# A change to a kernel

A Trainium2 kernel in raw Bass. Each change is traced through the code before it is run; then its result is given, and at the end why.

## The inputs

From the reference program:

~~~python
kernel_name = 'mk_conv_preact_d2_conv_nchw256_51a3bc'
~~~

The reference program's inputs, by name, type and shape:

~~~text
x: float32 [8, 256, 28, 28]
L0_conv_w_p1: float32 [18, 256, 3, 3]
L0_conv_b_p1: float32 [18]
L0_conv_w_m1: float32 [9, 256, 3, 3]
L0_conv_b_m1: float32 [9]
L0_conv_w_c1: float32 [1024, 256, 3, 3]
L0_conv_w_p2: float32 [18, 1024, 3, 3]
L0_conv_b_p2: float32 [18]
L0_conv_w_m2: float32 [9, 1024, 3, 3]
L0_conv_b_m2: float32 [9]
L0_conv_w_c2: float32 [256, 1024, 3, 3]
L1_conv_Wq: float32 [256, 256]
L1_conv_Wk: float32 [256, 256]
L1_conv_Wv: float32 [256, 256]
L1_conv_Wout: float32 [256, 768]
L1_conv_bout: float32 [256]
~~~

## The kernel

This version passes the check below. Parts that the changes do not touch are left out, as marked.

~~~python
from contextlib import ExitStack
import numpy as np
import concourse.bass as bass
from concourse import mybir
ALU = mybir.AluOpType
ACT = mybir.ActivationFunctionType
F32 = mybir.dt.float32
F16 = mybir.dt.float16
I32 = mybir.dt.int32
AX = mybir.AxisListType
ABSMAX = bass.bass_isa.ReduceOp.absmax
B, C, HID, S = 8, 256, 1024, 28
PIX = S * S
TAPS = 9
OFF = 3 * TAPS
RB = 4
BP = RB * S
NB = S // RB
JW = TAPS * BP
# ... lines 20 to 24 left out
HALF = PIX // 2
FAR = 2.999
GN_EPS = 1e-5
HEADS, HD = 8, 32
WINDOWS = (1, 2, 4)
VW = 2 * HD + 1
Q_UP, S_DOWN, V_UP, O_UP = 2.0 ** 15, 2.0 ** -20, 2.0 ** 8, 2.0 ** 10
NORM_EPS = 1e-6 * Q_UP * Q_UP * S_DOWN * V_UP
W_SLOTS, W_SLOT = 18, 1024
# ... lines 34 to 40 left out
def constants():
# ... lines 42 to 53 left out
    masks = np.zeros((BP, len(WINDOWS), 2 * NB - 1, RB, S), np.float16)
# ... lines 55 to 66 left out
def since(count):
    return count + START
# ... lines 69 to 78 left out
def three_passes(pe, out, lhs, rhs, start, stop):
    for i, (a, b) in enumerate(LO_HI):
        mm = pe.matmul(out, lhs(a), rhs(b), start=start and i == 0, stop=stop and i == 2,
# ... lines 82 to 130 left out
def offset_conv_pe(pe, ps, w, xp, tiles):
    steps = [(kt, n, a, b) for kt in range(tiles) for n in range(TAPS) for a, b in LO_HI]
    for half in range(2):
        for i, (kt, n, a, b) in enumerate(steps):
            g = i % 4
            top = n // 3 + half * (S // 2)
            mm = pe.matmul(ps[32 * g:32 * g + 32, half, 0:HALF], w(kt, n, a),
# ... lines 138 to 173 left out
    to = to.rearrange("r (k q) -> k r q", q=BP)
# ... lines 175 to 201 left out
        def sb(name, shape, dt=F32):
            return ctx.enter_context(nc.sbuf_tensor(name, shape, dt))
# ... lines 204 to 216 left out
class Weights:
# ... lines 218 to 241 left out
    def split_low(self, dve, inv, k):
        for c in range(W_SLOTS):
            dve.wait_ge(k.s_whi, since(c + 1))
            dve.scalar_tensor_tensor(self.half(c, 1), self.words(c + 1), inv, self.half(c, 0),
                                     ALU.mult, ALU.subtract).then_inc(k.s_wlo, 1)
def largest_weight_pool(pool, maxes, most, k):
    pool.wait_ge(k.s_wmax, since(W_SLOTS + 1))
    pool.partition_all_reduce(most[:], maxes[:, W_SLOTS:W_SLOTS + 1], 128, ABSMAX
                              ).then_inc(k.s_wmax, 1)
def offset_weights_dve(dve, wo32, wo, maxes2, most2, osc, kept, k, p, m, extra=None):
# ... lines 252 to 261 left out
    dve.scalar_tensor_tensor(osc[:, 1:2], kept.rows[:, 1:2], kept.scale_of(m, OFF), osc[:, 0:1],
                             ALU.mult, ALU.add).then_inc(k.s_osc, 1)
    dve.wait_ge(k.s_osc, since(2))
    if extra is not None:
        dve.tensor_scalar(osc[:, 1:2], osc[:, 1:2], extra, None, ALU.mult).then_inc(k.s_osc, 1)
    dve.wait_ge(k.s_wohi, since(2))
    for a, z, name in ((0, 2 * TAPS, p), (2 * TAPS, OFF, m)):
        dve.scalar_tensor_tensor(wo[:, 1, :, a:z], wo32[:, :, a:z], kept.inv_of(name),
                                 wo[:, 0, :, a:z], ALU.mult, ALU.subtract).then_inc(k.s_wolo, 1)
def offset_weights_pool(pool, maxes2, most2, k):
    pool.wait_ge(k.s_womax, since(2))
    pool.partition_all_reduce(most2[:], maxes2[:], 128, ABSMAX).then_inc(k.s_womax, 1)
# ... lines 274 to 282 left out
def stage_norm(nc, kept, wts, x, w1, woff1, boff1, consts, xT_d, pos_d):
    with ExitStack() as c:
        def sb(name, shape, dt=F32):
            return c.enter_context(nc.sbuf_tensor("n_" + name, shape, dt))
# ... lines 287 to 296 left out
        maxes, most = sb("maxes", [128, W_SLOTS + 1]), sb("most", [128, 1])
# ... lines 298 to 316 left out
        block = stage_block(nc, c)
        @block.sync
        def _(sp):
            for t, name in ((kept.grp, "grp"), (kept.ident, "ident"), (kept.sel, "sel"),
                            (kept.negq, "negq"), (kept.rows, "rows"), (p0n, "p0n")):
                sp.dma_start(t[:], consts[name]).then_inc(k.s_const, 16)
            sp.dma_start(bo[:], boff1).then_inc(k.s_const, 16)
            sp.dma_start(wo32[:], woff1).then_inc(k.s_wo, 16)
            for b in range(B):
                sp.dma_start(xs[:, :, b, :], x[b].rearrange("(k p) i j -> p k (i j)", p=128)
                             ).then_inc(s_img[b], 16)
            wts.load(sp, w1, k)
            with sp.Fori(0, B) as b:
                sp.wait_ge(k.s_xthi, since(len(TWOS) * (b + 1)))
                sp.wait_ge(k.s_xtlo, since(len(TWOS) * (b + 1)))
                sp.dma_start(xT_d[b], xt[:].rearrange("p t h c -> p (t h c)")).then_inc(k.s_xtout, 16)
                store_positions_sp(sp, b, pos_d[b], pos, msk, k)
            sp.wait_ge(k.s_xtout, since(16 * B))
            sp.wait_ge(k.s_posout, since(32 * B))
        @block.gpsimd
        def _(pool):
            pool.memset(wo[:], 0.0).then_inc(k.s_zero, 1)
            pool.memset(xp[:], 0.0).then_inc(k.s_zero, 1)
            pool.memset(reach[:], 0.0).then_inc(k.s_zero, 1)
            offset_weights_pool(pool, maxes2, most2, k)
            far_flag_pool(pool, reach, k)
            largest_weight_pool(pool, maxes, most, k)
        @block.vector
        def _(dve):
            dve.wait_ge(k.s_const, since(16 * 7))
# ... lines 347 to 349 left out
            with dve.Fori(0, B) as b:
# ... lines 351 to 366 left out
                for i, ts in enumerate(TWOS):
                    dve.wait_ge(k.s_xthi, since(len(TWOS) * b + i + 1))
                    dve.tensor_tensor(xt[:, ts, 1, :], two(psT, i, ts), xt[:, ts, 0, :],
                                      ALU.subtract).then_inc(k.s_xtlo, 1)
# ... lines 371 to 373 left out
            dve.wait_ge(k.s_wmax, since(W_SLOTS + 2))
# ... lines 375 to 377 left out
        def _(act):
            offset_weights_act(act, wo32, wo, kept, k, "p1", "m1")
            gn_statistics_act(act, gn, k)
            act.wait_ge(k.s_zero, since(3))
            act.wait_ge(k.s_const, since(16 * 7))
            act.wait_ge(k.s_osc, since(2))
            with act.Fori(0, B) as b:
                act.wait_ge(k.s_conv, since(b))
                for ct in range(CT):
                    act.wait_ge(k.s_xn, since(CT * b + ct + 1))
                    act.activation(xp[:, ct, 0, 1:1 + S, 1:1 + S],
                                   xn[:, ct, :].rearrange("p (i j) -> p i j", j=S), ACT.Copy
                                   ).then_inc(k.s_xphi, 1)
                act.wait_ge(k.s_xtout, since(16 * b))
                for i, ts in enumerate(TWOS):
                    act.wait_ge(k.s_tr, since(len(TWOS) * b + i + 1))
                    act.activation(xt[:, ts, 0, :], two(psT, i, ts), ACT.Copy).then_inc(k.s_xthi, 1)
                offsets_act(act, b, psA, psB, quarters, osc[:, 1:2], bo, offs, msk, k)
            wts.split_high(act, kept.inv_of("w1"), k)
        @block.tensor
        def _(pe):
            pe.wait_ge(k.s_const, since(16 * 7))
            gn_statistics_pe(pe, kept.grp, gn, k)
            pe.wait_ge(k.s_wolo, since(2))
            with pe.Fori(0, B) as b:
                pe.wait_ge(k.s_xn, since(CT * (b + 1)))
                pe.wait_ge(k.s_xtlo, since(len(TWOS) * b))
                for t in range(NB):
                    for ct in range(CT):
                        mm = pe.transpose(psT[:, t // 2, (t % 2) * C + ct * 128:
                                              (t % 2) * C + (ct + 1) * 128],
                                          xn[:, ct, t * BP:(t + 1) * BP], kept.ident[:])
                    if t % 2 or t == NB - 1:
                        mm.then_inc(k.s_tr, 1)
                pe.wait_ge(k.s_xplo, since(CT * (b + 1)))
                pe.wait_ge(k.s_quarters, since(2 * b))
                offset_conv_pe(pe, psA, lambda kt, n, h: wo[:, h, kt * TAPS + n, :],
                               lambda kt, h: xp[:, kt, h], CT).then_inc(k.s_conv, 1)
                sum_quarters_pe(pe, b, psB, kept.sel, quarters, k)
# ... lines 417 to 428 left out
def earlier(b, n, slots, per_image):
    return per_image * b + max(0, n - slots + 1)
def wait_both(sp, first, second):
    for _, count in (first, second):
# ... lines 433 to 436 left out
class Sampler:
    def __init__(self, nc, c, stage, kept, plan, pos_slots, g_at, g_free):
        def sb(name, shape, dt=F32):
            return c.enter_context(nc.sbuf_tensor(f"{stage}_{name}", shape, dt))
# ... lines 441 to 456 left out
    def load(self, sp, b, n, pos_d):
# ... lines 458 to 460 left out
        wait_both(sp, (k.s_col, earlier(b, n, 2, L)), (k.s_drow, rows_used))
# ... lines 462 to 466 left out
    def landed(self, eng, sems, b, m):
        L, slots = len(self.plan.loads), len(sems)
        in_slot = len(range(m % slots, L, slots))
        eng.wait_ge(sems[m % slots], since(16 * (in_slot * b + m // slots + 1)))
# ... lines 471 to 496 left out
    def dve(self, dve, b, upto):
# ... lines 498 to 500 left out
        for n in range(start, upto):
            t, m = p.pairs[n][1], p.load_of[n]
            if p.first[m] == n:
# ... lines 504 to 507 left out
                dve.tensor_tensor(self.col[:, m % self.slots, :], self.dcol[:],
                                  self.cm[:, m % 2, 1, :], ALU.mult).then_inc(k.s_col, 1)
# ... lines 510 to 523 left out
        (hi, shape), (lo, _) = self.g_at(n, 0), self.g_at(n, 1)
# ... lines 525 to 535 left out
def stage_layer1(nc, kept, wts, xT_d, pos_d, h_d):
    with ExitStack() as c:
        def sb(name, shape, dt=F32):
            return c.enter_context(nc.sbuf_tensor("l_" + name, shape, dt))
# ... lines 540 to 557 left out
        smp = Sampler(nc, c, "l", kept, None, 2, g_at, None)
        smp.g_free = lambda act, b, n: act.wait_ge(k.s_pair, since(earlier(b, n, GS, len(smp.plan.pairs))))
        block = stage_block(nc, c)
# ... lines 561 to 564 left out
        def sample_block(pe, b, plan, r):
            pairs = plan.of_unit(r)
            for n in pairs:
                pe.wait_ge(smp.k.s_glo, since(len(plan.pairs) * b + n + 1))
                t = plan.pairs[n][1]
                for ct in range(CT):
                    for h in range(2):
                        if n == pairs[0]:
                            pe.wait_ge(k.s_xolo, since(4 * NB * b + max(0, 4 * (r - 1) + 2 * ct + h + 1)))
                        mm = three_passes(pe, ps_x[:, 2 * ct + h, 0:JW // 2],
# ... lines 575 to 577 left out
                        if n == pairs[-1] and 2 * ct + h < 3:
                            mm.then_inc(k.s_xo, 1)
                mm.then_inc(k.s_pair, 1)
        @block.sync
        def _(sp):
            def store_h(b, i):
                sp.wait_ge(k.s_h, since(HT * (2 * b + i + 1)))
                for j, r in enumerate(GROUPS[i]):
                    sp.dma_start(h_d[b, r], hb[:, j].rearrange("p m q -> p (m q)")
                                 ).then_inc(k.s_hout, 16)
            def image(b, first):
                for r in range(NB):
                    if r == 2:
                        if not first:
                            store_h(b - 1, 1)
                        sp.wait_ge(k.s_pair, since(len(smp.plan.pairs) * b))
                        sp.dma_start(xt[:].rearrange("p t h c -> p (t h c)"), xT_d[b]
                                     ).then_inc(k.s_xtin, 16)
                    if r == GROUPS[1][0] + 1:
                        store_h(b, 0)
                    smp.load(sp, b, r, pos_d)
            def emit(band):
                start(band)
                image(0, True)
                with sp.Fori(1, B) as b:
                    image(b, False)
                store_h(B - 1, 1)
                sp.wait_ge(k.s_hout, since(16 * NB * B))
            both_bands(sp, kept, 0, emit)
        @block.scalar
        def _(act):
# ... lines 609 to 638 left out
        def _(dve):
# ... lines 640 to 667 left out
        def _(pe):
            def emit(band):
                start(band)
                plan = smp.plan
                with pe.Fori(0, B) as b:
                    pe.wait_ge(k.s_xtin, since(16 * (b + 1)))
                    for i, rs in enumerate(GROUPS):
                        for r in rs:
                            sample_block(pe, b, plan, r)
                        pe.wait_ge(k.s_xolo, since(4 * (NB * b + rs[-1] + 1)))
                        for m in range(HT):
                            pe.wait_ge(k.s_h, since(earlier(2 * b + i, m, 4, HT)))
                            for kt in range(CT * TAPS):
                                ct, n = divmod(kt, TAPS)
                                mm = three_passes(
                                    pe, ps_h[:, m % 4, 0:len(rs) * BP],
                                    lambda a: wts.half(kt, a)[:, m * 128:(m + 1) * 128],
                                    lambda a: xo[:, ct, a, 0:len(rs), n * BP:(n + 1) * BP],
                                    kt == 0, kt == CT * TAPS - 1)
                            mm.then_inc(k.s_conv, 1)
            both_bands(pe, kept, 0, emit)
def stage_offsets2(nc, kept, wts, w2, woff2, boff2, consts, h_d, pos_d):
    with ExitStack() as c:
        def sb(name, shape, dt=F32):
            return c.enter_context(nc.sbuf_tensor("o_" + name, shape, dt))
# ... lines 693 to 699 left out
        maxes, most = sb("maxes", [128, W_SLOTS + 1]), sb("most", [128, 1])
# ... lines 701 to 716 left out
        block = stage_block(nc, c)
# ... lines 718 to 734 left out
        def _(sp):
            sp.dma_start(p0n[:], consts["p0n"]).then_inc(k.s_const, 16)
            sp.dma_start(bo[:], boff2).then_inc(k.s_const, 16)
            sp.dma_start(wo32[:], woff2).then_inc(k.s_wo, 16)
            def load(bb, i):
                for n in range(NB * i, NB * (i + 1)):
                    sp.wait_ge(k.s_hplo, since(earlier(bb, n, HS, ROUND)))
                    sp.dma_start(hs[:, n % HS].rearrange("p m q -> p (m q)"),
                                 h_d[bb * 2 + i, n % NB]).then_inc(s_hin[n % HS], 16)
            by_image(sp, load, lambda b: store_positions_sp(sp, b, pos_d[b], pos, msk, k))
            wts.load(sp, w2, k)
            sp.wait_ge(k.s_posout, since(32 * B))
        @block.gpsimd
        def _(pool):
            pool.memset(wo[:], 0.0).then_inc(k.s_zero, 1)
            pool.partition_all_reduce(kept.hmax[:, 1:2], kept.hmax[:, 0:1], 128, ABSMAX
                                      ).then_inc(k.s_hall, 1)
            pool.memset(hp[:], 0.0).then_inc(k.s_zero, 1)
            pool.memset(reach[:], 0.0).then_inc(k.s_zero, 1)
            offset_weights_pool(pool, maxes2, most2, k)
            far_flag_pool(pool, reach, k)
            largest_weight_pool(pool, maxes, most, k)
        @block.vector
        def _(dve):
            dve.wait_ge(k.s_hall, since(1))
            power_of_two(dve, k.s_hscale, kept.hmax[:, 1:2], kept.scale_of("h"), kept.inv_of("h"))
            dve.wait_ge(k.s_const, since(16 * 2))
            offset_weights_dve(dve, wo32, wo, maxes2, most2, osc, kept, k, "p2", "m2",
                               kept.scale_of("h", OFF))
            dve.wait_ge(k.s_zero, since(3))
            def split(bb, i):
                for t in range(NB):
                    n = NB * i + t
                    dve.wait_ge(s_hin[n % HS], since(16 * (USES[n % HS] * bb + n // HS + 1)))
                    dve.tensor_scalar(hs[:, n % HS], hs[:, n % HS], kept.inv_of("h"), None,
                                      ALU.mult).then_inc(k.s_hs, 1)
                    dve.wait_ge(k.s_hphi, since(ROUND * bb + n + 1))
                    for m in range(HT):
                        ins = dve.tensor_tensor(inner(1, i, t)[:, m], as_rows(n % HS)[:, m],
                                                inner(0, i, t)[:, m], ALU.subtract)
                    ins.then_inc(k.s_hplo, 1)
            by_image(dve, split, lambda b: positions_dve(dve, b, offs, p0n, pos, reach, k))
            far_flag_dve(dve, reach, kept.rows, kept.far[:, 1:2], k)
            wts.largest(dve, maxes, k)
            dve.wait_ge(k.s_wmax, since(W_SLOTS + 2))
            power_of_two(dve, k.s_wscale, most[:], kept.scale_of("w2"), kept.inv_of("w2"))
            wts.split_low(dve, kept.inv_of("w2"), k)
        @block.scalar
        def _(act):
            offset_weights_act(act, wo32, wo, kept, k, "p2", "m2")
            act.wait_ge(k.s_zero, since(3))
            act.wait_ge(k.s_const, since(16 * 2))
            act.wait_ge(k.s_osc, since(3))
            def split(bb, i):
                if not (isinstance(bb, int) and bb == 0):
                    act.wait_ge(k.s_conv, since(2 * bb + i - 1))
                for t in range(NB):
                    n = NB * i + t
                    act.wait_ge(k.s_hs, since(ROUND * bb + n + 1))
                    for m in range(HT):
                        ins = act.activation(inner(0, i, t)[:, m], as_rows(n % HS)[:, m], ACT.Copy)
                    ins.then_inc(k.s_hphi, 1)
            by_image(act, split, lambda b: offsets_act(act, b, psA, psB, quarters, osc[:, 1:2], bo,
                                                       offs, msk, k))
            wts.split_high(act, kept.inv_of("w2"), k)
        @block.tensor
        def _(pe):
            pe.wait_ge(k.s_wolo, since(2))
            with pe.Fori(0, B // 2) as bb:
                for i in range(2):
                    b = 2 * bb + i
                    pe.wait_ge(k.s_hplo, since(NB * (b + 1)))
                    pe.wait_ge(k.s_quarters, since(2 * b))
                    offset_conv_pe(pe, psA, lambda kt, n, h: wo[:, h, kt * TAPS + n, :],
                                   lambda kt, h: hp[:, i, kt, h], HT).then_inc(k.s_conv, 1)
                    sum_quarters_pe(pe, b, psB, kept.sel, quarters, k)
def stage_layer2(nc, kept, wts, h_d, pos_d, x, x1_d):
    with ExitStack() as c:
        def sb(name, shape, dt=F32):
            return c.enter_context(nc.sbuf_tensor("m_" + name, shape, dt))
# ... lines 815 to 819 left out
        YS = 4
# ... lines 821 to 842 left out
        def g_at(n, h):
            u, _, r = smp.plan.pairs[n]
            at = (r - now["units"][u][1][0]) * BP
            return g[:, u % 2, h, :, at:at + BP], lambda v: v.rearrange("p (k q) -> p k q", q=BP)
        def g_free(act, b, n):
            u = smp.plan.pairs[n][0]
            act.wait_ge(k.s_unit, since(earlier(b, u, 2, len(now["units"]))))
        smp = Sampler(nc, c, "m", kept, None, 4, g_at, g_free)
        block = stage_block(nc, c)
# ... lines 852 to 854 left out
        def pieces(u):
            rs = now["units"][u][1]
# ... lines 857 to 863 left out
        def _(sp):
# ... lines 865 to 867 left out
            def emit(band):
                start(band)
                U = len(now["units"])
                def image(b, first):
                    done = 0
                    for u in range(U):
                        sp.wait_ge(k.s_hhlo, since(earlier(b, u, 2, U)))
# ... lines 875 to 892 left out
        def hin(eng, b, u, U):
            eng.wait_ge(s_hin[u % 2], since(16 * (len(range(u % 2, U, 2)) * b + u // 2 + 1)))
        def used(eng, b, y, U):
            n = y - YS
            if n < 0:
                eng.wait_ge(k.s_unit, since(U * b))
            elif n % NY == NY - 1:
                eng.wait_ge(k.s_unit, since(U * b + n // NY + 1))
            else:
                eng.wait_ge(k.s_out, since((NY - 1) * (U * b + n // NY) + n % NY + 1))
        @block.scalar
        def _(act):
            def emit(band):
                start(band)
                U = len(now["units"])
                def split(b, u):
                    hin(act, b, u, U)
                    act.wait_ge(k.s_y, since(NY * earlier(b, u, 2, U)))
                    act.activation(hh[:, u % 2, 0].rearrange("p m q -> p (m q)"), hs[:, u % 2],
                                   ACT.Copy, scale=kept.inv_of("h")).then_inc(k.s_hhhi, 1)
                with act.Fori(0, B) as b:
                    split(b, 0)
                    smp.act(act, b, smp.plan.of_unit(0)[-1] + 1)
                    for u in range(U):
                        ahead = smp.plan.of_unit(u + 1) if u + 1 < U else []
                        for j, (n0, nt) in enumerate(YC):
# ... lines 919 to 921 left out
                            act.activation(ys[:, y % YS, 0, 0:nt * C], ps_y[:, y % YS, 0:nt * C],
                                           ACT.Copy).then_inc(k.s_yhi, 1)
# ... lines 924 to 930 left out
        def _(dve):
# ... lines 932 to 934 left out
            def emit(band):
                start(band)
                U = len(now["units"])
                def split(b, u):
                    dve.wait_ge(k.s_hhhi, since(U * b + u + 1))
                    dve.scalar_tensor_tensor(hh[:, u % 2, 1].rearrange("p m q -> p (m q)"),
                                             hs[:, u % 2], kept.inv_of("h"),
                                             hh[:, u % 2, 0].rearrange("p m q -> p (m q)"),
                                             ALU.mult, ALU.subtract).then_inc(k.s_hhlo, 1)
                with dve.Fori(0, B) as b:
                    split(b, 0)
                    smp.dve(dve, b, smp.plan.of_unit(0)[-1] + 1)
                    for u in range(U):
                        ahead = smp.plan.of_unit(u + 1) if u + 1 < U else []
                        for j, (n0, nt) in enumerate(YC):
# ... lines 950 to 956 left out
                            if ahead and 1 <= j <= len(ahead):
                                smp.dve(dve, b, ahead[j - 1] + 1)
                    smp.dves = 0
                    dve.wait_ge(k.s_unit, since(U * (b + 1)))
                    dve.wait_ge(k.s_xin, since(16 * (b + 1)))
                    for mt in range(CT):
                        for i, grp in enumerate(GROUPS):
                            w = len(grp) * BP
                            into = xr[:, mt, grp[0] * BP:grp[0] * BP + w]
                            dve.scalar_tensor_tensor(into, ps_o[:, 2 * mt + i, 0:w], sw[:, 0:1],
                                                     into, ALU.mult, ALU.add).then_inc(k.s_fin, 1)
            both_bands(dve, kept, 1, emit)
        @block.tensor
        def _(pe):
            def emit(band):
                start(band)
                U = len(now["units"])
                def products(b, u, j):
# ... lines 975 to 978 left out
                    pe.wait_ge(k.s_ylo, since(earlier(b, y, YS, NY * U)))
                    for m in range(HT):
                        at = 4096 * j + m * nt * C
                        mm = three_passes(pe, ps_y[:, y % YS, 0:nt * C],
# ... lines 983 to 986 left out
                    mm.then_inc(k.s_y, 1)
                def sample(b, u, j, begun):
                    n0, nt = YC[j]
                    y = NY * u + j
                    if j == 0:
                        pe.wait_ge(smp.k.s_glo, since(len(smp.plan.pairs) * b
                                   + smp.plan.of_unit(u)[-1] + 1))
# ... lines 994 to 996 left out
                    for d in range(nt):
                        for mt in range(CT):
                            for i, cols, at in pieces(u):
                                first = (mt, i) not in begun
                                begun.add((mt, i))
                                mm = three_passes(
# ... lines 1003 to 1006 left out
                    mm.then_inc(k.s_unit if j == NY - 1 else k.s_out, 1)
                with pe.Fori(0, B) as b:
                    begun = set()
                    steps = [(u, j) for u in range(U) for j in range(NY)]
                    products(b, 0, 0)
                    for n, (u, j) in enumerate(steps):
                        if n + 1 < len(steps):
                            products(b, *steps[n + 1])
                        sample(b, u, j, begun)
            both_bands(pe, kept, 1, emit)
def stage_attention(nc, kept, ins, x1_d, qk_d, out):
    with ExitStack() as c:
        def sb(name, shape, dt=F32):
            return c.enter_context(nc.sbuf_tensor("a_" + name, shape, dt))
        def psum(name, shape, dt=F32):
            return c.enter_context(nc.psum_tensor("a_" + name, shape, dt))
        NW, KT = len(WINDOWS), len(WINDOWS) * CT
        CW = NW * VW
        reaches = [window_blocks(S // w) for w in WINDOWS]
        def reached(w, t):
            return [r for r in range(NB) if reaches[w][0] <= r - t <= reaches[w][1]]
        wide = [max(len(reached(w, t)) for t in range(NB)) * BP for w in range(NW)]
        xb = sb("x", [128, 2, CT, PIX])
        xn = sb("xn", [128, CT, PIX])
        xh = sb("xh", [128, CT, 2, PIX], F16)
        gn = gn_buffers(sb)
        cur = sb("cur", [128, 2 * CT])
        wqkv = sb("wqkv", [128, 2, CT, 3, C], F16)
        wo = sb("wo", [128, 2, KT, C], F16)
        maxes, most = sb("maxes", [128, 4]), sb("most", [128, 4])
        so = sb("so", [128, 1])
        bo = sb("bo", [128, CT])
        qf = sb("qf", [128, 2, PIX])
        qh = sb("qh", [128, 2 * CT, 2, PIX], F16)
        stacks = sb("stacks", [96, 2, HEADS, PIX], F16)
# ... lines 1042 to 1049 stand in the diff
        num = sb("num", [BP, NB * NW, HD])
        o = sb("o", [128, NB * NW, C])
        ot = sb("ot", [128, KT, 2, PIX], F16)
        sq = ot[0:BP].rearrange("p k h q -> p (k h q)").bitcast(F32)[:, 0:NB * C]
        w32 = o[:].rearrange("p a b -> p (a b)")
        w32qkv = w32[:, 0:CT * 3 * C].rearrange("p (t i o) -> p t i o", t=CT, i=3)
        w32o = w32[:, CT * 3 * C:CT * 3 * C + KT * C].rearrange("p (t o) -> p t o", t=KT)
        ps_s = psum("ps_s", [128, 2, 2, 512])
        ps_a = psum("ps_a", [128, 4, 512])
# ... lines 1059 to 1077 stand in the diff
        def _(sp):
            sp.dma_start(w32qkv, ins["wqkv"]).then_inc(k.s_w, 16)
            sp.dma_start(w32o, ins["wout"]).then_inc(k.s_w, 16)
            sp.dma_start(bo[:], ins["bout"]).then_inc(k.s_const, 16)
            sp.dma_start(masks[:], ins["masks"]).then_inc(k.s_const, 16)
            for b in range(B):
                if b >= 2:
                    sp.wait_ge(k.s_gn, since(2 * CT * (b - 1)))
# ... lines 1086 to 1088 left out
            with sp.Fori(0, B) as b:
# ... lines 1090 to 1095 left out
                wait_both(sp, (k.s_qout, 32 * (b + 1)), (k.s_s, NS * b))
                for i, order in enumerate(((0, 0, 1), (0, 1, 0))):
                    for j, h in enumerate(order):
                        for m in range(CT):
                            src = qk_d[i, m].rearrange("(a d) h q -> d a h q", d=HD)[:, :, h, :]
                            sp.dma_start(stacks[HD * j:HD * (j + 1), i, m * 4:(m + 1) * 4, :], src
                                         ).then_inc(k.s_stack, 16)
                sp.wait_ge(k.s_ybias, since(CT * (b + 1)))
# ... lines 1104 to 1135 stand in the diff
                              ).then_inc(k.s_num, 1)
            dve.wait_ge(k.s_den, since(g + 1))
            dve.reciprocal(rec[:, 1, :], rec[:, 0, :]).then_inc(k.s_rec, 1)
            dve.wait_ge(k.s_rec, since(g + 1))
            dve.wait_ge(k.s_num, since(g + 1))
            dve.wait_ge(k.s_tr, since(2 * KT * b))
            dve.tensor_tensor(o[0:BP, :, head * HD:(head + 1) * HD], num[:],
                              rec[:, 1, :].unsqueeze(2).broadcast_to([BP, NB * NW, HD]),
                              ALU.mult).then_inc(k.s_o, 1)
        @block.vector
        def _(dve):
            dve.wait_ge(k.s_w, since(32))
            for i in range(3):
                dve.tensor_reduce(maxes[:, i:i + 1], w32qkv[:, :, i, :], AX.XY, ALU.max,
                                  apply_absolute_value=True).then_inc(k.s_wmax, 1)
            dve.tensor_reduce(maxes[:, 3:4], w32o, AX.XY, ALU.max, apply_absolute_value=True
                              ).then_inc(k.s_wmax, 1)
            dve.wait_ge(k.s_wmax, since(5))
            a = SCALES["q"]
            power_of_two(dve, k.s_wscale, most[:], kept.scale[:, a:a + 4], kept.inv[:, a:a + 4])
            dve.tensor_scalar(so[:], kept.scale_of("o"), 1 / O_UP, None, ALU.mult).then_inc(k.s_so, 1)
            dve.wait_ge(k.s_so, since(1))
            for i, name in enumerate(NAMES):
                dve.wait_ge(k.s_whi, since(i + 1))
                dve.scalar_tensor_tensor(wqkv[:, 1, :, i, :], w32qkv[:, :, i, :], kept.inv_of(name),
                                         wqkv[:, 0, :, i, :], ALU.mult, ALU.subtract
                                         ).then_inc(k.s_wlo, 1)
            dve.wait_ge(k.s_whi, since(4))
            dve.scalar_tensor_tensor(wo[:, 1], w32o, kept.inv_of("o"), wo[:, 0], ALU.mult,
                                     ALU.subtract).then_inc(k.s_wlo, 1)
            gn_statistics_dve(dve, s_img, lambda ct, b: xb[:, b % 2, ct, :], gn, k)
            dve.wait_ge(k.s_const, since(32))
            dve.wait_ge(k.s_wlo, since(4))
            with dve.Fori(0, B) as b:
# ... lines 1170 to 1173 left out
                for ct in range(CT):
                    dve.tensor_scalar(xn[:, ct, :], xb[:, 0, ct, :], cur[:, ct:ct + 1],
                                      cur[:, CT + ct:CT + ct + 1], ALU.subtract, ALU.mult
                                      ).then_inc(k.s_xn, 1)
                for ct in range(CT):
                    dve.wait_ge(k.s_xhi, since(CT * b + ct + 1))
                    dve.tensor_tensor(xh[:, ct, 1, :], xn[:, ct, :], xh[:, ct, 0, :], ALU.subtract
                                      ).then_inc(k.s_xlo, 1)
                for i in range(2 * CT):
                    dve.wait_ge(k.s_qhi, since(2 * CT * b + i + 1))
                    dve.scalar_tensor_tensor(qh[:, i, 1, :], qf[:, i % 2, :], Q_UP, qh[:, i, 0, :],
                                             ALU.mult, ALU.subtract).then_inc(k.s_qlo, 1)
                dve.wait_ge(k.s_vf, since(NB * (b + 1)))
                dve.wait_ge(k.s_y, since(2 * CT * b))
                flat = vf[:].rearrange("p t c -> p (t c)")
                dve.tensor_tensor(sq, flat, flat, ALU.mult).then_inc(k.s_sq, 1)
                dve.wait_ge(k.s_sq, since(b + 1))
                dve.tensor_reduce(norm[:, 0, :], sq.rearrange("p (h d) -> p h d", d=HD), AX.X,
                                  ALU.add).then_inc(k.s_n2, 1)
                dve.wait_ge(k.s_n1, since(b + 1))
                dve.tensor_scalar(norm[:, 1, :], norm[:, 1, :], 1e-12, None, ALU.max
                                  ).then_inc(k.s_rn, 1)
                dve.wait_ge(k.s_rn, since(2 * b + 1))
                dve.reciprocal(norm[:, 1, :], norm[:, 1, :]).then_inc(k.s_rn, 1)
                dve.wait_ge(k.s_rn, since(2 * b + 2))
                by_head = flat.rearrange("p (h d) -> p h d", d=HD)
                dve.tensor_tensor(by_head, by_head, norm[:, 1, :].unsqueeze(2)
                                  .broadcast_to([BP, NB * HEADS, HD]), ALU.mult).then_inc(k.s_vn, 1)
                vv = v[:].rearrange("p t h d -> p (t h) d")
# ... lines 1203 to 1225 stand in the diff
                    for i, grp in enumerate(GROUPS):
                        n = 2 * kt + i
                        a, w = grp[0] * BP, len(grp) * BP
                        dve.wait_ge(k.s_othi, since(2 * KT * b + n + 1))
                        dve.scalar_tensor_tensor(ot[:, kt, 1, a:a + w], ps_s[:, kt % 2, i, 0:w],
                                                 O_UP, ot[:, kt, 0, a:a + w], ALU.mult,
                                                 ALU.subtract).then_inc(k.s_otlo, 1)
                dve.wait_ge(k.s_yout, since(16 * b))
                for mt in range(CT):
                    for i, grp in enumerate(GROUPS):
                        a, w = grp[0] * BP, len(grp) * BP
                        dve.wait_ge(k.s_y, since(2 * CT * b + 2 * mt + i + 1))
                        dve.scalar_tensor_tensor(xb[:, 1, mt, a:a + w], ps_a[:, 2 * mt + i, 0:w],
                                                 so[:, 0:1], xb[:, 0, mt, a:a + w], ALU.mult,
                                                 ALU.add).then_inc(k.s_ysum, 1)
        @block.scalar
        def _(act):
            act.wait_ge(k.s_wscale, since(3))
            for i, name in enumerate(NAMES):
                act.activation(wqkv[:, 0, :, i, :], w32qkv[:, :, i, :], ACT.Copy,
                               scale=kept.inv_of(name)).then_inc(k.s_whi, 1)
            act.activation(wo[:, 0], w32o, ACT.Copy, scale=kept.inv_of("o")).then_inc(k.s_whi, 1)
            gn_statistics_act(act, gn, k)
            act.wait_ge(k.s_const, since(32))
            with act.Fori(0, B) as b:
                for ct in range(CT):
                    act.wait_ge(k.s_xn, since(CT * b + ct + 1))
                    act.activation(xh[:, ct, 0, :], xn[:, ct, :], ACT.Copy).then_inc(k.s_xhi, 1)
                act.wait_ge(k.s_qout, since(32 * b))
                for i in range(2 * CT):
                    act.wait_ge(k.s_qk, since(2 * CT * b + i + 1))
                    act.wait_ge(k.s_qlo, since(earlier(b, i, 2, 2 * CT)))
                    act.activation(in_two(qf[:, i % 2, :]), halves(ps_s[:, i % 2]), ACT.Sigmoid,
                                   scale=kept.scale_of(NAMES[i // CT])).then_inc(k.s_sig, 1)
                    act.wait_ge(k.s_sig, since(2 * CT * b + i + 1))
                    act.activation(qh[:, i, 0, :], qf[:, i % 2, :], ACT.Copy, scale=Q_UP
                                   ).then_inc(k.s_qhi, 1)
                act.wait_ge(k.s_vlo, since(b))
                for t in range(NB):
                    act.wait_ge(k.s_vps, since(NB * b + t + 1))
                    act.activation(vf[:, t, :], ps_a[0:BP, t % 4, 0:C], ACT.Copy,
                                   scale=kept.scale_of("v", BP)).then_inc(k.s_vf, 1)
                act.wait_ge(k.s_n2, since(b + 1))
                act.activation(norm[:, 1, :], norm[:, 0, :], ACT.Sqrt).then_inc(k.s_n1, 1)
                act.wait_ge(k.s_vn, since(b + 1))
                act.wait_ge(k.s_av, since(HEADS * b))
                act.activation(v[:].rearrange("p t h d -> p (t h) d")[:, :, 0:HD],
                               vf[:].rearrange("p t (h d) -> p (t h) d", d=HD), ACT.Copy, scale=V_UP
                               ).then_inc(k.s_vhi, 1)
# ... lines 1275 to 1282 stand in the diff
                sums(act, b, HEADS - 1)
                for kt in range(KT):
                    for i, grp in enumerate(GROUPS):
                        n = 2 * kt + i
                        a, w = grp[0] * BP, len(grp) * BP
                        act.wait_ge(k.s_tr, since(2 * KT * b + n + 1))
                        act.activation(ot[:, kt, 0, a:a + w], ps_s[:, kt % 2, i, 0:w], ACT.Copy,
                                       scale=O_UP).then_inc(k.s_othi, 1)
                for mt in range(CT):
                    act.wait_ge(k.s_ysum, since(2 * CT * b + 2 * mt + 2))
                    act.activation(xb[:, 1, mt, :], xb[:, 1, mt, :], ACT.Identity,
                                   bias=bo[:, mt:mt + 1]).then_inc(k.s_ybias, 1)
        @block.tensor
        def _(pe):
            gn_statistics_pe(pe, kept.grp, gn, k)
            pe.wait_ge(k.s_wlo, since(4))
# ... lines 1299 to 1308 stand in the diff
                pe.wait_ge(k.s_otlo, since(2 * KT * b))
                for i in range(2 * CT):
                    pe.wait_ge(k.s_qhi, since(earlier(b, i, 2, 2 * CT)))
                    which, mt = divmod(i, CT)
                    for h in range(2):
                        for ct in range(CT):
                            mm = three_passes(
                                pe, ps_s[:, i % 2, h, 0:HALF],
                                lambda a: wqkv[:, a, ct, which, mt * 128:(mt + 1) * 128],
                                lambda a: xh[:, ct, a, h * HALF:(h + 1) * HALF], ct == 0,
                                ct == CT - 1)
                    mm.then_inc(k.s_qk, 1)
                pe.wait_ge(k.s_ysum, since(2 * CT * b))
                for t in range(NB):
                    pe.wait_ge(k.s_vf, since(earlier(b, t, 4, NB)))
                    for ct in range(CT):
                        mm = three_passes(pe, ps_a[0:BP, t % 4, 0:C],
                                          lambda a: xh[:, ct, a, t * BP:(t + 1) * BP],
                                          lambda a: wqkv[:, a, ct, 2, :], ct == 0, ct == CT - 1)
                    mm.then_inc(k.s_vps, 1)
                pe.wait_ge(k.s_stack, since(192 * (b + 1)))
                pe.wait_ge(k.s_qlo, since(2 * CT * (b + 1)))
# ... lines 1331 to 1348 stand in the diff
                                               sm[w][:, n % 2, h, (r - rs[0]) * BP:
                                                     (r - rs[0] + 1) * BP],
                                               v[:, t, head, 0:cols], start=r // 2 not in begun,
                                               stop=True, skip_group_check=True)
                                begun.add(r // 2)
                    mm.then_inc(k.s_avt if t < NB - 1 else k.s_av, 1)
                for kt in range(KT):
                    pe.wait_ge(k.s_o, since(HEADS * (b + 1)))
                    pe.wait_ge(k.s_otlo, since(2 * KT * b + max(0, 2 * (kt - 1))))
                    for i, grp in enumerate(GROUPS):
                        for j, r in enumerate(grp):
                            w, ct = divmod(kt, CT)
                            mm = pe.transpose(ps_s[:, kt % 2, i, j * BP:(j + 1) * BP],
                                              o[0:BP, r * NW + w, ct * 128:(ct + 1) * 128],
# ... lines 1363 to 1369 stand in the diff
                        for kt in range(KT):
                            mm = three_passes(pe, ps_a[:, 2 * mt + i, 0:w],
                                              lambda a_: wo[:, a_, kt, mt * 128:(mt + 1) * 128],
                                              lambda a_: ot[:, kt, a_, a:a + w], kt == 0,
                                              kt == KT - 1)
                        mm.then_inc(k.s_y, 1)
def build(nc, ins, out, upto=9, shown=()):
# ... lines 1377 to 1379 left out
    xT_d = dram("xT_d", [B, BP, NB * 2 * C], F16)
# ... lines 1381 to 1383 left out
    x1_d = dram("x1_d", [B, 128, CT * PIX])
    q_d = dram("q_d", [2, CT, 128, 2, PIX], F16)
# ... lines 1386 to 1401 left out
def launch_arrays(x, w_p1, b_p1, w_m1, b_m1, w_c1, w_p2, b_p2, w_m2, b_m2, w_c2, Wq, Wk, Wv, Wout, bout):
# ... lines 1403 to 1409 left out
    qkv = np.stack([w.T for w in (Wq, Wk, Wv)], 0).reshape(3, CT, 128, C).transpose(2, 1, 0, 3)
# ... lines 1411 to 1430 left out
~~~

## The check

Each version is built for the chip and then run in the instruction-level simulator with its race detector on. The run must end, and the outputs must be finite and agree with the reference within bounds. A version can fail by a data race, a semaphore race, a deadlock, NaN or inf, wrong values, a read of memory that it has not written, or a refusal by the build. The simulator fills memory that was never written with NaN and refuses most reads of bytes that still belong to an earlier tile.

## Change 1, to the kernel above

~~~diff
--- before.py
+++ after.py
@@ -1042,8 +1042,10 @@
         vf = sb("vf", [BP, NB, C])
         norm = sb("norm", [BP, 2, NB * HEADS])
         v = sb("v", [BP, NB, HEADS, VW], F16)
-        sh = sb("sh", [BP, 2, 2, PIX], F16)
-        sm = [sb(f"sm{w}", [BP, 2, 2, wide[w]], F16) for w in range(NW)]
+        SS = 3
+        sh = sb("sh", [BP, SS, 2, PIX], F16)
+        sm = [sb(f"sm{w}", [BP, SS, 2, wide[w]], F16) for w in range(NW)]
+        POOLS = 1
         masks = sb("masks", [BP, NW, (2 * NB - 1) * BP], F16)
         av = sb("av", [BP, NB * NW, VW])
         rec = sb("rec", [BP, 2, NB * NW])
@@ -1059,19 +1061,25 @@
         class Sem:
             (s_const, s_w, s_wmax, s_wscale, s_whi, s_wlo, s_gn, s_gmm, s_sqrt, s_so, s_ones, s_x,
              s_cur, s_xn, s_xhi, s_xlo, s_qk, s_sig, s_qhi, s_qlo, s_qout, s_stack, s_vps, s_vf,
-             s_sq, s_n2, s_n1, s_rn, s_vn, s_vhi, s_vlo, s_s, s_shi, s_slo, s_sm, s_avt, s_av,
+             s_sq, s_n2, s_n1, s_rn, s_vn, s_vhi, s_vlo, s_s, s_shi, s_slo, s_sm, s_smp, s_avt, s_av,
              s_avs, s_den, s_rec, s_num, s_o, s_tr, s_othi, s_otlo, s_y, s_ysum, s_ybias, s_yout) = semaphores(
                 nc, "a",
                 "const w wmax wscale whi wlo gn gmm sqrt so ones x cur xn xhi xlo qk sig qhi qlo "
-                "qout stack vps vf sq n2 n1 rn vn vhi vlo s shi slo sm avt av avs den rec num o "
+                "qout stack vps vf sq n2 n1 rn vn vhi vlo s shi slo sm smp avt av avs den rec num o "
                 "tr othi otlo y ysum ybias yout")
         k = Sem
         s_img = [semaphore(nc, f"a_x{b}") for b in range(B)]
         gn.ps_mean, gn.ps_var = ps_a[:, 0, 0:B * CT], ps_a[:, 1, 0:B * CT]
         block = stage_block(nc, c)
+        BANKS = (NB + 1) // 2
         NS = HEADS * NB
         def halves(ps):
             return ps[:, :, 0:HALF]
+        def flat_s(n):
+            return ps_s[0:BP, n % 2].rearrange("p h q -> p (h q)")
+        def columns(w, t):
+            rs = reached(w, t)
+            return rs[0] * BP, (rs[-1] + 1) * BP
         def in_two(t):
             return t.rearrange("p (h q) -> p h q", q=HALF)
         @block.sync
@@ -1104,32 +1112,45 @@
                 sp.dma_start(out[b].rearrange("(k p) i j -> p k (i j)", p=128), xb[:, 1]
                              ).then_inc(k.s_yout, 16)
             sp.wait_ge(k.s_yout, since(16 * B))
-        @block.gpsimd
-        def _(pool):
-            pool.memset(v[:, :, :, HD:HD + 1], V_UP).then_inc(k.s_ones, 1)
-            pool.wait_ge(k.s_wmax, since(4))
-            pool.partition_all_reduce(most[:], maxes[:], 128, ABSMAX).then_inc(k.s_wmax, 1)
-        NAMES = ("q", "k", "v")
         def used_masked(eng, b, n):
-            m = n - 2
+            m = n - SS
             if m < 0:
                 eng.wait_ge(k.s_av, since(HEADS * b))
             elif m % NB == NB - 1:
                 eng.wait_ge(k.s_av, since(HEADS * b + m // NB + 1))
             else:
                 eng.wait_ge(k.s_avt, since((NB - 1) * (HEADS * b + m // NB) + m % NB + 1))
+        def mask(eng, n, w):
+            t = n % NB
+            a, z = columns(w, t)
+            m = (reached(w, t)[0] - t + NB - 1) * BP
+            return eng.tensor_tensor(sm[w][:, n % SS, :, 0:z - a], sh[:, n % SS, :, a:z],
+                                     masks[:, w, m:m + z - a].unsqueeze(1)
+                                     .broadcast_to([BP, 2, z - a]), ALU.mult)
+        @block.gpsimd
+        def _(pool):
+            pool.memset(v[:, :, :, HD:HD + 1], V_UP).then_inc(k.s_ones, 1)
+            pool.wait_ge(k.s_wmax, since(4))
+            pool.partition_all_reduce(most[:], maxes[:], 128, ABSMAX).then_inc(k.s_wmax, 1)
+            pool.wait_ge(k.s_const, since(32))
+            with pool.Fori(0, B) as b:
+                for n in range(NS):
+                    pool.wait_ge(k.s_slo, since(NS * b + n + 1))
+                    used_masked(pool, b, n)
+                    mask(pool, n, POOLS).then_inc(k.s_smp, 1)
+        NAMES = ("q", "k", "v")
         def sums(act, b, head):
             g = HEADS * b + head
             act.wait_ge(k.s_av, since(g + 1))
             act.wait_ge(k.s_o, since(g))
             flat = av[:].rearrange("p a d -> p (a d)")
-            act.activation(flat[:, 0:6 * CW].rearrange("p (x y) -> p x y", y=2 * CW),
-                           ps_a[0:BP, 0:3, 0:2 * CW], ACT.Copy).then_inc(k.s_avs, 1)
-            act.activation(flat[:, 6 * CW:7 * CW], ps_a[0:BP, 3, 0:CW], ACT.Copy
-                           ).then_inc(k.s_avs, 1)
+            for i in range(BANKS):
+                n = min(2, NB - 2 * i) * CW
+                act.activation(flat[:, 2 * i * CW:2 * i * CW + n], ps_a[0:BP, i, 0:n], ACT.Copy
+                               ).then_inc(k.s_avs, 1)
         def attention(dve, b, head):
             g = HEADS * b + head
-            dve.wait_ge(k.s_avs, since(2 * g + 2))
+            dve.wait_ge(k.s_avs, since(BANKS * (g + 1)))
             dve.tensor_scalar(rec[:, 0, :], av[:, :, HD], NORM_EPS, None, ALU.add
                               ).then_inc(k.s_den, 1)
             dve.tensor_tensor(num[:], av[:, :, 0:HD], av[:, :, HD + 1:VW], ALU.add
@@ -1203,23 +1224,22 @@
                 dve.wait_ge(k.s_vhi, since(b + 1))
                 dve.scalar_tensor_tensor(vv[:, :, HD + 1:VW], by_head, V_UP, vv[:, :, 0:HD],
                                          ALU.mult, ALU.subtract).then_inc(k.s_vlo, 1)
-                for n in range(NS):
-                    head, t = divmod(n, NB)
-                    dve.wait_ge(k.s_shi, since(NS * b + n + 1))
-                    dve.scalar_tensor_tensor(in_two(sh[:, n % 2, 1, :]), halves(ps_s[0:BP, n % 2]),
-                                             S_DOWN, in_two(sh[:, n % 2, 0, :]), ALU.mult,
-                                             ALU.subtract).then_inc(k.s_slo, 1)
-                    dve.wait_ge(k.s_slo, since(NS * b + n + 1))
-                    used_masked(dve, b, n)
+                for n in range(NS + 1):
+                    if n < NS:
+                        a, z = columns(0, n % NB)
+                        dve.wait_ge(k.s_shi, since(NS * b + n + 1))
+                        dve.scalar_tensor_tensor(sh[:, n % SS, 1, a:z], flat_s(n)[:, a:z], S_DOWN,
+                                                 sh[:, n % SS, 0, a:z], ALU.mult, ALU.subtract
+                                                 ).then_inc(k.s_slo, 1)
+                    if n == 0:
+                        continue
+                    dve.wait_ge(k.s_slo, since(NS * b + n))
+                    used_masked(dve, b, n - 1)
                     for w in range(NW):
-                        rs = reached(w, t)
-                        a, z = rs[0] * BP, (rs[-1] + 1) * BP
-                        m = (rs[0] - t + NB - 1) * BP
-                        dve.tensor_tensor(sm[w][:, n % 2, :, 0:z - a], sh[:, n % 2, :, a:z],
-                                          masks[:, w, m:m + z - a].unsqueeze(1)
-                                          .broadcast_to([BP, 2, z - a]), ALU.mult
-                                          ).then_inc(k.s_sm, 1)
-                    if t == 1 and head:
+                        if w != POOLS:
+                            mask(dve, n - 1, w).then_inc(k.s_sm, 1)
+                    head, t = divmod(n - 1, NB)
+                    if t == 2 and head:
                         attention(dve, b, head - 1)
                 attention(dve, b, HEADS - 1)
                 for kt in range(KT):
@@ -1275,8 +1295,10 @@
                 for n in range(NS):
                     head, t = divmod(n, NB)
                     act.wait_ge(k.s_s, since(NS * b + n + 1))
-                    act.wait_ge(k.s_sm, since(NW * earlier(b, n, 2, NS)))
-                    act.activation(in_two(sh[:, n % 2, 0, :]), halves(ps_s[0:BP, n % 2]), ACT.Copy,
+                    act.wait_ge(k.s_sm, since((NW - 1) * earlier(b, n, SS, NS)))
+                    act.wait_ge(k.s_smp, since(earlier(b, n, SS, NS)))
+                    a, z = columns(0, t)
+                    act.activation(sh[:, n % SS, 0, a:z], flat_s(n)[:, a:z], ACT.Copy,
                                    scale=S_DOWN).then_inc(k.s_shi, 1)
                     if t == 1 and head:
                         sums(act, b, head - 1)
@@ -1299,10 +1321,11 @@
             def scores(b, n):
                 head, t = divmod(n, NB)
                 pe.wait_ge(k.s_slo, since(earlier(b, n, 2, NS)))
+                rs = columns(0, t)
                 for h in range(2):
-                    mm = pe.matmul(ps_s[0:BP, n % 2, h, 0:HALF],
-                                   stacks[:, 1, head, t * BP:(t + 1) * BP],
-                                   stacks[:, 0, head, h * HALF:(h + 1) * HALF], start=True, stop=True)
+                    a, z = max(rs[0], 512 * h), min(rs[1], 512 * (h + 1))
+                    mm = pe.matmul(flat_s(n)[:, a:z], stacks[:, 1, head, t * BP:(t + 1) * BP],
+                                   stacks[:, 0, head, a:z], start=True, stop=True)
                 mm.then_inc(k.s_s, 1)
             with pe.Fori(0, B) as b:
                 pe.wait_ge(k.s_xlo, since(CT * (b + 1)))
@@ -1331,18 +1354,22 @@
                 pe.wait_ge(k.s_vf, since(NB * (b + 1)))
                 pe.wait_ge(k.s_vlo, since(b + 1))
                 scores(b, 0)
+                scores(b, 1)
                 for n in range(NS):
                     head, t = divmod(n, NB)
-                    if n + 1 < NS:
-                        scores(b, n + 1)
+                    if n + 2 < NS:
+                        scores(b, n + 2)
                     if t == 0:
                         begun = set()
-                        if head:
-                            pe.wait_ge(k.s_avs, since(2 * (HEADS * b + head)))
-                    for w in range(NW):
-                        pe.wait_ge(k.s_sm, since(NW * (NS * b + n) + w + 1))
+                    for w in (0, 2, 1):
+                        if w == POOLS:
+                            pe.wait_ge(k.s_smp, since(NS * b + n + 1))
+                        else:
+                            pe.wait_ge(k.s_sm, since((NW - 1) * (NS * b + n) + (1 if w == 0 else 2)))
                         rs = reached(w, t)
                         for r in rs:
+                            if head and r // 2 not in begun:
+                                pe.wait_ge(k.s_avs, since(BANKS * (HEADS * b + head - 1) + r // 2 + 1))
                             at = (r % 2) * CW + w * VW
                             for h, cols in ((0, VW), (1, HD + 1)):
                                 mm = pe.matmul(ps_a[0:BP, r // 2, at:at + cols],
@@ -1363,7 +1390,7 @@
                                               kept.ident[0:BP, 0:BP])
                         mm.then_inc(k.s_tr, 1)
                 pe.wait_ge(k.s_otlo, since(2 * KT * (b + 1)))
-                pe.wait_ge(k.s_avs, since(2 * HEADS * (b + 1)))
+                pe.wait_ge(k.s_avs, since(BANKS * HEADS * (b + 1)))
                 for mt in range(CT):
                     for i, grp in enumerate(GROUPS):
                         a, w = grp[0] * BP, len(grp) * BP
~~~

### Trace

1. The diff, hunk by hunk.
- Buffers: `sh` and `sm[w]` go from 2 slots to `SS = 3`; `POOLS = 1`.
- Semaphores: `s_smp` is added.
- Helpers: `BANKS = 4`, `flat_s(n)` (slot `n % 2` of `ps_s` as 1024 flat fp32 columns, two banks), `columns(w, t)`.
- GpSimd block: moves below `used_masked` (now `m = n - SS`) and gains a loop that masks window 1 and increments `s_smp`. `sums` issues 4 copies, one per bank of `ps_a`; `attention` waits `s_avs >= BANKS * (g + 1)`.
- Vector loop: runs to `NS + 1`, low half of step n, then masks of step n-1 for w = 0, 2; `attention` moves to `t == 2`.
- Scalar loop: waits on `s_sm` and `s_smp`, copies `flat_s(n)[:, a:z]`.
- `scores`: split at column 512, limited to `columns(0, t)`.
- Tensor loop: scores run two ahead; window order (0, 2, 1); per-bank `s_avs` waits.
- Last hunk: `s_avs >= BANKS * HEADS * (b + 1)`.

2. Constants. BP = 112, NB = 7, PIX = 784, VW = 65, CW = 195, NS = 56, NW = 3.

3. Does `scores` build for every t? For h = 0 the range is `max(rs[0], 0)` to `min(rs[1], 512)`; for h = 1 it is `max(rs[0], 512)` to `min(rs[1], 1024)`. Both are non-empty only if rs[0] < 512 < rs[1]. Block edges are 0, 112, ..., 448, 560, 672, 784. At t = 0 window 0 must reach r = 4 (z = 560); at t = 6 it must reach back to r = 4 (a = 448). `window_blocks` is left out. Window 0 is called with `S // 1 = 28` rows, the full image height, and `masks` has `2 * NB - 1 = 13` block offsets, -6 to 6. Those printed numbers point to a wide reach for window 0, not a reach under 4 blocks, but the exact value is not printed. With full reach the matmuls write columns 0:512 and 512:784, each inside one bank. The verdict is not rested on an empty slice.

4. Do windows 1 and 2 read only written columns of `sh`? They read `columns(w, t)`, while only `columns(0, t)` is written. Windows 1 and 2 are called with 14 and 7 against 28, so they are the smaller windows; containment depends on the left-out `window_blocks`. Source and destination use the same `a:z` in both `flat_s(n)` and `sh`, so pixel indices agree.

5. Scores two ahead with two PSUM slots. `scores(b, n + 2)` waits `s_slo >= NS*b + max(0, n + 1)`, the low half of step n, the last reader of slot `n % 2`. That instruction waited on `s_shi >= NS*b + n + 1`, so the Scalar read is also complete. At n = 0: `scores(b, 2)` waits `s_slo >= 1`; Vector step 0 needs `s_shi >= 1`, which needs `s_s >= 1`, given by `scores(b, 0)`. Earlier readers of `ps_s` are closed by `s_qlo >= 2*CT*(b+1)`.

6. Slots of `sh`. Scalar step n writes slot `n % 3` after `s_sm >= 2*(NS*b + max(0, n-2))` and `s_smp >= NS*b + max(0, n-2)`. At n = 3: `s_sm >= 2`, `s_smp >= 1`, the masks of step 0, slot 0. At n = 55: 108 would be step 53, and the wait is 2*53 = 106, steps 0 to 52; 52 % 3 = 55 % 3 = 1. At n = 0 of image b all earlier masks are done. The Vector low write waits `s_shi`, so it inherits these. `s_sm` has one incrementing engine, `s_smp` another, each alone.

7. Slots of `sm`. The mask of step n calls `used_masked` with m = n - 3. At n = 3, m = 0: `s_avt >= 6*8b + 1`. At n = 9, m = 6: `s_av >= 8b + 1`. At n = 55, m = 52, head 7, t = 3: `s_avt >= 6*(8b+7) + 4`. The Trainium skill, "PSUM — Partial Sum Buffer", states that matmuls complete in program order, so the increment on the last matmul covers all windows. Vector waits `s_slo >= NS*b + n` before masking step n-1, and GpSimd waits `NS*b + n + 1` for step n: both cover high and low halves.

8. GpSimd operands. `sm[1]`, `sh` and `masks` are SBUF, fp16, partitions 0 to 111; no PSUM operand. `masks` is covered by `pool.wait_ge(k.s_const, since(32))`. Consecutive GpSimd masks write different slots and read nothing GpSimd wrote. The Trainium skill does not say whether a broadcast fp16 input is refused there; the pattern is three dims with a zero step on a later dim.

9. Can the waits cycle? Tensor at n does `scores(n+2)` (needs low n), then needs masks n. Vector issues masks n in trip n+1, after low n+1, which needs Scalar n+1, which needs `scores(n+1)`, issued at Tensor trip n-1. Masks n need the Tensor step n-3. At a head change, Tensor n = 7 waits `s_avs >= 1`. `sums(0)` comes after Scalar n = 8, which needs `scores(8)` (Tensor trip 6) and masks of step 5, then `s_av >= 1` (trip 6). `sums(1)` after Scalar n = 15 waits `s_o >= 1`; `attention(0)` runs in Vector trip 10, needing low 10, Scalar 10, `scores(10)` at Tensor trip 8, which follows trip 7 and `sums(0)`. Each chain points backwards. Last trip: Vector n = 56 masks step 55, then `attention(7)` waits `s_avs >= 4*(8b+8)`, met by the final `sums`.

10. Per-bank release of `ps_a`. `sums` copies bank i with n = 390, 390, 390, 195 columns and leaves `s_avs = 4g + i + 1`. Tensor waits `4*(8b + head - 1) + r//2 + 1` before its first write into bank `r // 2`: head 1, r = 0 gives 1; r = 6 gives 4. Scalar is then reading only higher banks, which are different banks. For head 0 the earlier users are closed by `s_vf` and `s_ysum`. `begun` still gives `start=True` on the first matmul per bank; the order (0, 2, 1) uses disjoint columns, so other groups overwrite on clear bits and then add. `av` is rewritten after `s_o >= g`, issued after both readers of `av` were waited on through `s_den` and `s_num`.

11. Transposes into `ps_s` wait `s_o >= HEADS*(b+1)`, downstream of low 55. No gap.

12. SBUF. Bytes per partition in this stage: xb 12544, xn 6272, xh 6272, wqkv 6144, wo 6144, qf 6272, qh 12544, stacks 25088, vf 7168, v 7280, masks 8736, av 5460, num 2688, o 21504, ot 18816, sh 9408, sm at most 28224: about 186 KiB less small tiles at worst, growth at most 12544. The size of `kept` and `wts` that may stay live is left out; the total cannot be formed. If the weight slots stay allocated, space is tighter.

13. Weighing. No race, cycle or miscount follows from the printed lines. The riskiest new access is the Tensor write into `ps_a` while Scalar still copies other banks, closed by `pe.wait_ge(k.s_avs, since(BANKS * (HEADS * b + head - 1) + r // 2 + 1))`. Open risks lie in left-out code: an empty slice in `scores` if window 0 reaches under 4 blocks, SBUF space, and the GpSimd operand form, each a build refusal. The forecast is a pass.

Verdict before the run: it passes the check (chance of passing: 70 in 100).

### Result

The version read memory that it had not written, or went out of bounds.

~~~text
RuntimeError: Attempt to read data for sbuf tensor a_sm0 (id: 103) accessed memory that's potentially conflicting with
  - m_gh (line 814, 
~~~

## Trying a fix

The message refuses a read of `a_sm0` because bytes in it still belong to `m_gh`; it is cut after line 814. `mask` writes `sm[w][:, n % SS, ...]` with `SS = 3`, but the Tensor loop still reads `sm[w][:, n % 2, h, ...]`. Step 2 is masked into slot 2 and read from slot 0, which holds step 0. Likely `reached(0, 2)` has more blocks than `reached(0, 0)`, so that read runs past the columns step 0 wrote. Even inside them, the values are stale. The change to `SS` set this off by missing one reader. The matmul must take the slot that `mask` filled; narrowing the writer would undo the third slot. The printed `n % 2` of `ps_s` is right, as that buffer keeps two slots.

~~~diff
--- before.py
+++ after.py
@@ -1374,5 +1374,5 @@
                             for h, cols in ((0, VW), (1, HD + 1)):
                                 mm = pe.matmul(ps_a[0:BP, r // 2, at:at + cols],
-                                               sm[w][:, n % 2, h, (r - rs[0]) * BP:
+                                               sm[w][:, n % SS, h, (r - rs[0]) * BP:
                                                      (r - rs[0] + 1) * BP],
                                                v[:, t, head, 0:cols], start=r // 2 not in begun,
~~~

Writer and reader now share slot `n % SS` and the same columns. The waits on `s_sm` and `s_smp` come before each read, and `used_masked` with `m = n - SS` holds back the overwrite three steps later. The patch changes no count or space. A second fault could still hide in the later trips, in the per-bank `s_avs` release or in what `columns(0, t)` covers for the smaller windows, but the printed lines show none. Chance of passing: 87 in 100.

The patched version passed the check.

The pass bears out the slot mismatch. The patch cures the fault and gives up no overlap or part of the change. That `reached(0, 2)` has more blocks than `reached(0, 0)` remains a guess at the left-out `window_blocks`; no run prints it. Slot 0 need not still hold step 0 when Tensor reads it in step 2: the masks of step 3, which write slot 0, wait only for Tensor step 0 (`s_avt >= 48b + 1`), so they also race with that read. The patched version was not run on a chip, and no run tested the change's other hunks alone.

## Why change 1 failed

The rule comes from the code: the writer and the reader of a rotating buffer must name the same slot. In the original kernel the masks wrote `n % 2`, which protected the unchanged Tensor operand.

A chip would be harmed (not run). The slots agree only where n % 6 is 0 or 1, so most steps multiply `v` by another step's scores or by leftover bytes.

The trace in hindsight. Step 7, "Slots of `sm`", checked the writers' waits ("The mask of step n calls `used_masked` with m = n - 3") and assumed that Tensor step m reads slot `m % SS`. It never quoted the reader, which is printed just past the hunk's last context line. Writing both indices for n = 0 to 3 gives writer 0, 1, 2, 0 and reader 0, 1, 0, 1, a mismatch at n = 2. Step 10 visited the same matmul for `ps_a` and `begun` and passed over its operand.

Step 13's "No race, cycle or miscount follows from the printed lines" is therefore false, and so is its placing of the open risks in left-out code. Step 3 left the reach of window 0 open; the unwritten read likely means that it is less than full. The counts in steps 5, 6, 9, 10 and 12 hold on recount. The build refusals feared in step 13 did not occur, and the patched version, which keeps those lines, passed.

To carry over. When a change alters the slot count of a rotating buffer, list every use of that buffer's name, including unchanged lines outside the diff, and tabulate the writer's and the reader's slot index up to the first trip where the old and new modulus differ.
